# A change to a kernel

A Trainium2 kernel in raw Bass. Each change is traced through the code before it is run; then its result is given, and at the end why.

## The inputs

From the reference program:

~~~python
kernel_name = 'mk_conv_seq_d2_conv_nchw96_r2_b770cd'
~~~

The reference program's inputs, by name, type and shape:

~~~text
x: float32 [4, 48, 128, 128]
L0_conv_norm1_g: float32 [48]
L0_conv_norm1_b: float32 [48]
L0_conv_qkv_w: float32 [144, 48]
L0_conv_qkv_b: float32 [144]
L0_conv_rpb_table: float32 [225, 4]
L0_conv_proj_w: float32 [48, 48]
L0_conv_proj_b: float32 [48]
L0_conv_norm2_g: float32 [48]
L0_conv_norm2_b: float32 [48]
L0_conv_fc1_w: float32 [192, 48]
L0_conv_fc1_b: float32 [192]
L0_conv_fc2_w: float32 [48, 192]
L0_conv_fc2_b: float32 [48]
L0_conv_rel_idx: int32 [64, 64]
L1_conv_w1: float32 [288, 48]
L1_conv_g1: float32 [288]
L1_conv_b1: float32 [288]
L1_conv_m1: float32 [288]
L1_conv_v1: float32 [288]
L1_conv_wd: float32 [288, 1, 3, 3]
L1_conv_gd: float32 [288]
L1_conv_bd: float32 [288]
L1_conv_md: float32 [288]
L1_conv_vd: float32 [288]
L1_conv_w2: float32 [48, 288]
L1_conv_g2: float32 [48]
L1_conv_b2: float32 [48]
L1_conv_m2: float32 [48]
L1_conv_v2: float32 [48]
~~~

## The kernel

This version passes the check below. Parts that the changes do not touch are left out, as marked.

~~~python
from contextlib import ExitStack
import numpy as np
import concourse.bass as bass
from concourse import mybir
F32 = mybir.dt.float32
I32 = mybir.dt.int32
ALU = mybir.AluOpType
ACT = mybir.ActivationFunctionType
AX_X = mybir.AxisListType.X
P = 128
B, C, H, W = 4, 48, 128, 128
WS, NH = 8, 4
HD = C // NH
NT = WS * WS
EPS = 1e-5
ONE = 64
GW = 64
PAIRS = GW // (2 * WS)
TOK = PAIRS * 2 * NT
GROUPS = B * (H // WS) * (W // GW)
VB = 2 * 2 * (HD + 1)
NB = 96
MID = 112
HID0 = 4 * C
HID1 = 288
PH, PW = 10, 8
PIN, POUT = (PH + 2) * (PW + 2), PH * PW
PC, PR = 8, 13
PATCHES = PC * PR
HALF = PC * PW
SC = HALF + 2
CH = 96
CHUNKS = HID1 // CH
TCH = 32
LOADS = CH // TCH
TAPROW = 32
HALVES = B * 2
STRIPS = GROUPS // 2
UNITS = 24
def wait(eng, sem, n):
    if not isinstance(n, int) or n >= 1:
        eng.wait_ge(sem, n)
def bc(ap, axis, n):
    a = ap.unsqueeze(axis)
# ... lines 45 to 157 stand in the diff
        sem = lambda n: ctx.enter_context(nc.semaphore(n))
        ident = sb("ident", [P, P])
        headmask = sb("headmask", [P, NH])
        eps = sb("eps", [P, 1])
        w_qk = sb("w_qk", [P, 112])
        w_v, w_o = sb("w_v", [P, NB]), sb("w_o", [P, NB])
        qkv_w, qkv_b = sb("qkv_w", [C, 3 * C]), sb("qkv_b", [1, 3 * C])
# ... lines 165 to 171 stand in the diff
        cen2 = [sb(f"cenb{s}", [P, PAIRS, C]) for s in range(2)]
        sq, sq2 = sb("sq", [P, PAIRS, C]), sb("sqb", [P, PAIRS, C])
        xn = [sb(f"xn{s}", [P, PAIRS, C]) for s in range(2)]
        xnT = [sb(f"xnT{s}", [P, TOK]) for s in range(2)]
        qa = [sb(f"qa{s}", [P, TOK]) for s in range(2)]
        ks = sb("ks", [P, TOK])
        kb = [sb(f"kb{s}", [P, 2 * PAIRS, NH, NT]) for s in range(2)]
        vb = [sb(f"vb{s}", [P, 2 * PAIRS * VB + NB - VB]) for s in range(2)]
        top = [sb(f"top{s}", [P, PAIRS * NH]) for s in range(2)]
        prob = [sb(f"prob{s}", [P, PAIRS * NH, NT]) for s in range(2)]
        probT = sb("probT", [P, PAIRS, 2, P])
        rden = sb("rden", [P, 2 * PAIRS, 2])
# ... lines 184 to 195 stand in the diff
        stored = [sem(f"mid_stored{s}") for s in range(2)]
        x_turned, x_copied, sum_done, cen_done, sq_done, var_done, ln_done, rstd_done, xn_done = (
            sem(n) for n in ("x_turned", "x_copied", "sum_done", "cen_done", "sq_done", "var_done", "ln_done",
                             "rstd_done", "xn_done"))
        xnT_ready, xnT_copied, qk_ready, k_copied, q_copied, kb_done = (
            sem(n) for n in ("xnT_ready", "xnT_copied", "qk_ready", "k_copied", "q_copied", "kb_done"))
        v_ready, v_copied, s_ready, top_done, sub_done, exp_done = (
            sem(n) for n in ("v_ready", "v_copied", "s_ready", "top_done", "sub_done", "exp_done"))
        pT_ready, pT_copied, o_ready, rden_done, o_done, oT_ready, oT_copied, y_ready, res_done = (
            sem(n) for n in ("pT_ready", "pT_copied", "o_ready", "rden_done", "o_done", "oT_ready", "oT_copied",
# ... lines 206 to 212 stand in the diff
            for i in range(-2, 6):
                step(i, i % 2)
            with eng.Fori(6, GROUPS - 5, 2) as i:
                step(i, 0)
                step(i + 1, 1)
# ... lines 218 to 232 stand in the diff
                    sp.dma_start(xs[s][:, :], d["x_groups"][g]).then_inc(x_loaded[s], 16)
            def step(i, s):
                load(i + 4, s)
# ... lines 236 to 252 stand in the diff
                                   (x_copied, i + 1), (pT_copied, i - 2), (o_done, i - 2), (q_copied, i)):
                        if has(g):
                            pe.wait_ge(sem, g + 1)
                if has(i):
                    pe.wait_ge(q_copied, i + 1)
                    pe.wait_ge(kb_done, i + 1)
                    wait(pe, sub_done, i)
                    for n in range(2 * PAIRS):
                        if n == 2 * PAIRS - 2 and has(i + 1):
                            pe.wait_ge(xn_done, i + 2)
# ... lines 263 to 265 left out
                        mm = nc.tensor.matmul(ps_s[NT * w:NT * w + NT, p // 2, 256 * (p % 2):256 * (p % 2) + 256],
                                              qa[s][:, NT * n:NT * n + NT], kb[s][:, n, :, :], start=True, stop=True)
                    mm.then_inc(s_ready, 1)
                elif has(i + 1):
                    pe.wait_ge(xn_done, i + 2)
                if has(i + 1):
                    for p in range(PAIRS):
                        mm = nc.tensor.transpose(ps_t[0:C, P * p:P * p + P], xn[1 - s][:, p, :], ident[:, :])
                    mm.then_inc(xnT_ready, 1)
                if has(i - 1):
                    pe.wait_ge(exp_done, i)
                    wait(pe, pT_copied, i - 1)
                    for p in range(PAIRS):
                        for h in range(2):
                            src = prob[1 - s][:, NH * p + 2 * h:NH * p + 2 * h + 2, :]
                            at = 256 * (p % 2) + P * h
                            mm = nc.tensor.transpose(ps_p[:, p // 2, at:at + P], src, ident[:, :])
                    mm.then_inc(pT_ready, 1)
                if has(i):
                    wait(pe, o_done, i - 1)
                if has(i + 2):
                    pe.wait_ge(x_loaded[s], 8 * (i + 2 - s) + 16)
                    wait(pe, res_done, i - 2)
                if has(i):
                    for p in range(PAIRS):
                        mm = nc.tensor.matmul(ps_v[:, C * p:C * p + NB], xnT[s][:, P * p:P * p + P], w_v[:, :],
                                              start=True, stop=True)
                    mm.then_inc(v_ready, 1)
                if has(i + 2):
                    for p in range(PAIRS):
                        mm = nc.tensor.transpose(ps_x[:, C * p:C * p + C], xs[s][:, P * p:P * p + P], ident[0:C, 0:C])
                    mm.then_inc(x_turned, 1)
# ... lines 298 to 305 left out
                if has(i - 2):
                    for p in range(PAIRS):
                        mm = nc.tensor.transpose(ps_t[0:C, P * p:P * p + P], o[:, p, :], ident[:, :])
                    mm.then_inc(oT_ready, 1)
                if has(i - 1):
# ... lines 311 to 313 left out
                    for p in range(PAIRS):
                        for h in range(2):
                            at = VB * (2 * p + h)
                            mm = nc.tensor.matmul(ps_v[:, at:at + NB], probT[:, p, h, :], vb[1 - s][:, at:at + NB],
                                                  start=True, stop=True)
                    mm.then_inc(o_ready, 1)
                if has(i - 2):
                    pe.wait_ge(oT_copied, i - 1)
                    if has(i + 2):
                        pe.wait_ge(x_copied, i + 3)
                    for p in range(PAIRS):
                        mm = nc.tensor.matmul(ps_x[:, C * p:C * p + NB], oT[:, P * p:P * p + P], w_o[:, :],
                                              start=True, stop=True)
                    mm.then_inc(y_ready, 1)
# ... lines 328 to 363 stand in the diff
                    wait(dve, oT_ready, i - 2)
                    for w in range(2):
                        t = slice(NT * w, NT * w + NT)
                        v5 = ps_v[t, 0:2 * PAIRS * VB].rearrange("q (b w h e) -> q b w h e", w=2, h=2, e=HD + 1)
                        nc.vector.reciprocal(rden[t, :, :], v5[:, :, w, :, HD]).then_inc(rden_done, 1)
                    dve.wait_ge(rden_done, 2 * i - 2)
                    for w in range(2):
                        t = slice(NT * w, NT * w + NT)
                        v5 = ps_v[t, 0:2 * PAIRS * VB].rearrange("q (b w h e) -> q b w h e", w=2, h=2, e=HD + 1)
                        last = nc.vector.tensor_tensor(
                            o[t, :, :].rearrange("q p (a h e) -> q (p a) h e", a=2, h=2), v5[:, :, w, :, 0:HD],
                            bc(rden[t, :, :], 3, HD), ALU.mult)
                    last.then_inc(o_done, 1)
                if has(i - 3):
                    dve.wait_ge(y_ready, i - 2)
                    wait(dve, stored[1 - s], 8 * (i - 3 - (1 - s)))
# ... lines 380 to 384 left out
                    nc.vector.tensor_reduce(sums2[1 - s][:, :], m, AX_X, ALU.add).then_inc(sum2_done, 1)
                    dve.wait_ge(sum2_done, i - 2)
                    nc.vector.scalar_tensor_tensor(cen2[1 - s][:, :, :], bc(sums2[1 - s][:, :], 2, C), -1.0 / C, m,
                                                   ALU.mult, ALU.add).then_inc(cen2_done, 1)
# ... lines 389 to 395 left out
                if has(i + 2):
                    dve.wait_ge(x_copied, i + 3)
                    x = xtok[:, bass.ds(i + 2, 1), :, :].rearrange("q g p c -> q (g p) c")
                    nc.vector.tensor_reduce(sums[s][:, :], x, AX_X, ALU.add).then_inc(sum_done, 1)
                    dve.wait_ge(sum_done, i + 3)
                    nc.vector.scalar_tensor_tensor(cen[s][:, :, :], bc(sums[s][:, :], 2, C), -1.0 / C, x,
                                                   ALU.mult, ALU.add).then_inc(cen_done, 1)
                if has(i + 1):
                    dve.wait_ge(k_copied, i + 2)
                    for h in range(NH):
                        last = nc.vector.tensor_scalar(
                            kb[1 - s][ONE:ONE + C, :, h, :], ks[ONE:ONE + C, :].rearrange("q (n m) -> q n m", m=NT),
                            headmask[ONE:ONE + C, h:h + 1], None, ALU.mult)
                    last.then_inc(kb_done, 1)
                if has(i + 2):
                    dve.wait_ge(sq_done, i + 3)
                    nc.vector.tensor_reduce(sq_sums[s][:, :], sq[:, :, :], AX_X, ALU.add).then_inc(var_done, 1)
                if has(i - 3):
                    dve.wait_ge(sq2_done, i - 2)
                    nc.vector.tensor_reduce(sq_sums2[1 - s][:, :], sq2[:, :, :], AX_X, ALU.add).then_inc(var2_done, 1)
            schedule(dve, step)
# ... lines 417 to 423 stand in the diff
                    nc.scalar.activation(xnT[1 - s][0:C, :], ps_t[0:C, :], ACT.Copy).then_inc(xnT_copied, 1)
                if has(i - 1):
                    act.wait_ge(pT_ready, i)
                    nc.scalar.activation(probT[:, :, :, :].rearrange("q p h n -> q (p h n)"),
                                         ps_p[:, :, :].rearrange("q b n -> q (b n)"), ACT.Copy).then_inc(pT_copied, 1)
                if has(i):
                    act.wait_ge(v_ready, i + 1)
                    for h in range(2):
                        for w in range(2):
                            dst = vb[s][NT * h:NT * h + NT, 0:2 * PAIRS * VB].rearrange(
                                "q (b w h e) -> q b w h e", w=2, h=2, e=HD + 1)[:, :, w, h, 0:HD]
                            src = ps_v[NT * w:NT * w + NT, 0:PAIRS * C].rearrange("q (b h e) -> q b h e", h=2, e=HD)
# ... lines 436 to 441 stand in the diff
                if has(i + 1):
                    act.wait_ge(qk_ready, i + 2)
                    wait(act, kb_done, i + 1)
                    nc.scalar.activation(ks[ONE:ONE + C, :], ps_k[ONE:ONE + C, :], ACT.Copy).then_inc(k_copied, 1)
                    nc.scalar.activation(qa[1 - s][ONE:ONE + C, :], ps_k[0:C, :], ACT.Copy).then_inc(q_copied, 1)
                if has(i - 2):
                    act.wait_ge(oT_ready, i - 1)
                    nc.scalar.activation(oT[0:C, :], ps_t[0:C, :], ACT.Copy).then_inc(oT_copied, 1)
                if has(i):
                    act.wait_ge(sub_done, i + 1)
                    nc.scalar.activation(prob[s][:, :, :], prob[s][:, :, :], ACT.Exp).then_inc(exp_done, 1)
                if has(i + 2):
                    act.wait_ge(var_done, i + 3)
                    nc.scalar.activation(lnv[s][:, :], sq_sums[s][:, :], ACT.Ln, bias=eps[:, :], scale=1.0 / C)\
# ... lines 456 to 467 left out
        def _(pool):
            def step(i, s):
                if has(i - 3):
                    pool.wait_ge(cen2_done, i - 2)
                    nc.gpsimd.tensor_tensor(sq2[:, :, :], cen2[1 - s][:, :, :], cen2[1 - s][:, :, :], ALU.mult)\
                        .then_inc(sq2_done, 1)
                if has(i + 2):
                    pool.wait_ge(cen_done, i + 3)
                    nc.gpsimd.tensor_tensor(sq[:, :, :], cen[s][:, :, :], cen[s][:, :, :], ALU.mult).then_inc(sq_done, 1)
                    pool.wait_ge(rstd_done, i + 3)
                    nc.gpsimd.tensor_tensor(xn[s][:, :, :], cen[s][:, :, :], bc(rstd[s][:, :], 2, C), ALU.mult)\
                        .then_inc(xn_done, 1)
                if has(i - 3):
                    pool.wait_ge(rstd2_done, i - 2)
                    nc.gpsimd.tensor_tensor(mid[1 - s][:, :, 0:C], cen2[1 - s][:, :, :], bc(rstd2[1 - s][:, :], 2, C),
                                            ALU.mult).then_inc(mid_done, 1)
            schedule(pool, step)
def mlp(nc, d, block, room, psum, stored, emptied):
    REST = HID0 - P
    with ExitStack() as ctx:
        used = [0]
        def sb(name, shape):
            size = int(np.prod(shape[1:]))
            at, used[0] = used[0], used[0] + size
            t = room[0:shape[0], at:at + size]
            if len(shape) == 2:
                return t
            axes = "abc"[:len(shape) - 1]
            return t.rearrange(f"q ({' '.join(axes)}) -> q {' '.join(axes)}", **dict(zip(axes, shape[1:])))
        sem = lambda n: ctx.enter_context(nc.semaphore(n))
        ident = sb("ident2", [P, P])
# ... lines 499 to 505 left out
        mid = [sb(f"midb{s}", [P, 2, PAIRS, MID]) for s in range(2)]
# ... lines 507 to 511 left out
        ps_t, ps_h, ps_y = psum[:, 0:2, :], psum[:, 2:5, :], psum[:, 5:7, :]
        fixed, w_loaded, w_bias, w_ready = sem("m_fixed"), sem("m_loaded"), sem("m_bias"), sem("m_ready")
        loaded = [sem(f"mid_loaded{s}") for s in range(2)]
        gelu_done, y_done = emptied
        turned, ln_copied, x_copied, hid_ready, y_ready = (
            sem(n) for n in ("m_turned", "m_ln_copied", "m_x_copied", "m_hid_ready", "m_y_ready"))
# ... lines 518 to 528 left out
        def _(sp):
            sp.wait_ge(fixed, 1)
            for dst, src in ((ident[:, :], d["ident"]), (fc1[:, :], d["fc1_wT"]), (g[:, :], d["n2_g"]), (b[:, :], d["n2_b"]),
                             (w2[:, 0:C], d["fc2_wT"][0:P, :]), (w2r[0][0:REST, 0:C], d["fc2_wT"][P:HID0, :]),
                             (w2r[1][REST:P, 0:C], d["fc2_wT"][P:HID0, :]), (b1[:, :], d["fc1_b"][0:P, :]),
                             (b1r[0:REST, :], d["fc1_b"][P:HID0, :]), (b1r[REST:P, :], d["fc1_b"][P:HID0, :]),
                             (b2c[0:C, :], d["fc2_b"]), (b2c[ONE:ONE + C, :], d["fc2_b"])):
                sp.dma_start(dst, src).then_inc(w_loaded, 16)
            def load(j, s):
                if has(j):
                    wait(sp, turned, j - 1)
                    sp.dma_start(mid[s][:, :, :, :].rearrange("q k p e -> q k (p e)"),
                                 d["mid_strips"][j]).then_inc(loaded[s], 16)
            def step(j, s):
                load(j + 3, 1 - s)
                if has(j - 1):
                    sp.wait_ge(y_done, j)
                    for k in range(2):
                        x0 = (GW + 1) * k
                        sp.dma_start(d["img_strips"][:, j - 1, :, x0:x0 + GW + 1], y[1 - s][64 * k:64 * k + C, :, k:k + GW + 1])\
                            .then_inc(stored[1 - s], 16)
            load(0, 0)
            load(1, 1)
            schedule(sp, step)
# ... lines 553 to 617 left out
        def _(act):
            act.wait_ge(w_ready, 2)
            def step(j, s):
                if has(j + 1):
                    act.wait_ge(turned, j + 2)
                    nc.scalar.activation(lnT[1 - s][0:C, :, :].rearrange("q k t -> q (k t)"),
                                         ps_t[0:C, :, :].rearrange("q k t -> q (k t)"), ACT.Copy).then_inc(ln_copied, 1)
                if has(j):
                    for k in range(3):
                        act.wait_ge(hid_ready, 3 * j + k + 1)
                        nc.scalar.activation(hid[s][:, k, :], ps_h[:, k, :], ACT.Gelu,
                                             bias=(b1r if k == 2 else b1)[:, 0:1]).then_inc(gelu_done, 1)
            schedule(act, step)
def conv(nc, d):
    with ExitStack() as ctx:
        sb = lambda n, s: ctx.enter_context(nc.sbuf_tensor(n, s, F32))
        sem = lambda n: ctx.enter_context(nc.semaphore(n))
        ident = sb("ident3", [P, P])
        eps = sb("eps3", [P, 1])
# ... lines 637 to 647 left out
        mats = [sb(f"mats{s}", [PIN + 1, TCH, POUT]) for s in range(LOADS)]
        h2T = [[sb(f"h2T{s}{k}", [P, 5 * POUT]) for k in range(2)] for s in range(2)]
        y = sb("yc", [P, PR * PH, PC // 2 * PW])
        psum = ctx.enter_context(nc.psum_tensor("psum2", [P, 8, 512], F32))
        ring = [psum[:, s, :] for s in range(4)]
        ps_t = [psum[:, 4 + k, :] for k in range(2)]
        ps_y = [psum[:, 6 + s, :] for s in range(2)]
        fixed, w_loaded, root, w_ready = sem("c_fixed"), sem("c_loaded"), sem("c_root"), sem("c_ready")
# ... lines 656 to 658 left out
        turned, copied = sem("c_turned"), sem("c_copied")
# ... lines 660 to 702 left out
        block = ctx.enter_context(nc.Block(name="mlp_conv"))
# ... lines 704 to 749 left out
        def _(sp):
            for s in range(LOADS):
                sp.dma_start(mats[s][:, :, :], d["conv_mats"][s]).then_inc(mats_loaded[s], 16)
        mlp(nc, d, block, room, psum, img_stored, (mlp_gelu, mlp_done))
        @block.sync
        def _(sp):
            for s in range(2):
                sp.wait_ge(img_stored[s], 32 * (STRIPS // 2))
            def load_half(b, hx, h):
                for j in range(PR):
                    slot, nth = place_of(j)
                    wait(sp, cut, PR * h + nth)
                    lo, hi, off = piece_rows(j)
                    sp.dma_start(piece[slot][:, off:off + hi - lo, :],
                                 d["img_images"][:, b, lo:hi, HALF * hx:HALF * hx + SC]).then_inc(piece_loaded[slot], 16)
            def chunk(b, hx, c, last):
                k = number(b, hx, c)
                if c == CHUNKS - 1 and more(b, hx):
                    load_half(b + hx, 1 - hx, 2 * b + hx + 1)
                if not last:
                    for s in range(LOADS):
                        sp.wait_ge(unit_ready, UNITS * (2 * k + 1) + UNITS // LOADS * (s + 1))
                        sp.dma_start(mats[s][:, :, :], d["conv_mats"][LOADS * ((c + 1) % CHUNKS) + s])\
                            .then_inc(mats_loaded[s], 16)
                if c == CHUNKS - 1:
                    sp.wait_ge(y_done, NSTEP * (k + 1))
                    for r in range(2):
                        sp.dma_start(d["out"][4 * b + 2 * hx + r], y[64 * r:64 * r + C, 0:H, :].rearrange("c y x -> c (y x)"))\
                            .then_inc(y_stored, 16)
            schedule(sp, lambda: None, chunk)
            sp.wait_ge(y_stored, 32 * HALVES + 32)
        @block.tensor
        def _(pe):
# ... lines 783 to 801 left out
            def chunk(b, hx, c, last):
# ... lines 803 to 818 left out
                for n in range(NSTEP + 1):
# ... lines 820 to 829 left out
                    if n >= 1:
# ... lines 831 to 834 left out
                        for r in range(2):
                            mm = nc.tensor.matmul(ps_y[(n - 1) % 2][64 * r:64 * r + 64, 0:POUT * m], w2[:, c, :],
# ... lines 837 to 840 left out
        def _(act):
            act.wait_ge(w_loaded, 16 * 19)
            nc.scalar.activation(e["t"], e["v"], ACT.Sqrt, bias=eps[0:C, :]).then_inc(root, 1)
            nc.scalar.activation(q["t"][:, :], q["v"][:, :], ACT.Sqrt, bias=eps[0:CH, :]).then_inc(root, 1)
            nc.scalar.activation(c2["t"][:, :], c2["v"][:, :], ACT.Sqrt, bias=eps[:, :]).then_inc(root, 1)
            def units(k2, expand):
                for j in range(0, UNITS, 2):
                    act.wait_ge(unit_ready, UNITS * k2 + j + 1)
                    evacuate(True, j, expand).then_inc(unit_act, 1)
            def chunk(b, hx, c, last):
                k = number(b, hx, c)
                units(2 * k + 1, False)
                if not last:
                    units(2 * k + 2, True)
                for n in range(NSTEP):
                    m = STEPS[n][2]
                    for r in range(2):
                        act.wait_ge(turned, 2 * (NSTEP * k + n) + r + 1)
                        nc.scalar.activation(h2T[n % 2][r][0:CH, 0:POUT * m], ps_t[r][0:CH, 0:POUT * m], ACT.Copy)\
                            .then_inc(copied, 1)
            def first():
                units(0, True)
                for s in range(2):
                    act.wait_ge(img_stored[s], 32 * (STRIPS // 2))
            schedule(act, first, chunk)
        @block.vector
        def _(dve):
            dve.wait_ge(root, 3)
            for t, v in ((e, 1), (q, 1), (c2, 1)):
                last = nc.vector.reciprocal(t["v"][...], t["t"][...])
            last.then_inc(w_ready, 1)
            dve.wait_ge(w_ready, 1)
            for t in (e, q, c2):
                last = nc.vector.tensor_tensor(t["t"][...], t["v"][...], t["g"][...], ALU.mult)
            last.then_inc(w_ready, 1)
            dve.wait_ge(w_ready, 2)
# ... lines 877 to 879 left out
            nc.vector.tensor_tensor(w2[0:CH, :, 0:C], w2[0:CH, :, 0:C], bc(q["t"][:, :], 1, CHUNKS), ALU.mult)\
                .then_inc(w_ready, 1)
            dve.wait_ge(w_ready, 3)
            for t in (e, c2):
                last = nc.vector.tensor_tensor(t["b"][...], t["b"][...], t["m"][...], ALU.subtract)
            last.then_inc(w_ready, 1)
            dve.wait_ge(w_ready, 4)
            nc.vector.tensor_copy(w1[ONE:ONE + 1, :, :], h1[0:1, CHUNKS:2 * CHUNKS, 0:CH]).then_inc(w_ready, 1)
            def next_piece(j, h):
                slot, _ = place_of(j)
# ... lines 890 to 897 left out
            def add(n, b, hx, c, k):
                pc, a, m = STEPS[n]
                dve.wait_ge(y_ready, NSTEP * k + n + 1)
                rows = slice(PH * a, PH * (a + m))
                cols = slice(PW * pc, PW * pc + PW)
                dst = y[:, rows, cols]
                src = ps_y[n % 2][:, 0:POUT * m].rearrange("q (r x) -> q r x", x=PW)
                if c == 0:
                    if n == 0:
                        dve.wait_ge(y_stored, 32 * (2 * b + hx) + 32)
                    for r in range(2):
# ... lines 909 to 911 left out
                        last = nc.vector.tensor_tensor(
                            y[t, rows, cols].rearrange("q (j r) x -> q j r x", j=m),
                            ps_y[n % 2][t, 0:POUT * m].rearrange("q (j r x) -> q j r x", j=m, x=PW), x, ALU.add)
                    last.then_inc(y_done, 1)
                elif c == CHUNKS - 1:
                    nc.vector.scalar_tensor_tensor(dst, src, c2["b"][:, 0:1], dst, ALU.add, ALU.add).then_inc(y_done, 1)
                else:
                    nc.vector.tensor_tensor(dst, src, dst, ALU.add).then_inc(y_done, 1)
            def chunk(b, hx, c, last):
# ... lines 921 to 926 left out
                if not last:
                    units(2 * k + 2, True)
                for n in range(NSTEP + 1):
                    if n >= 1:
                        add(n - 1, b, hx, c, k)
            def first():
                units(0, True)
                for s in range(2):
                    dve.wait_ge(img_stored[s], 32 * (STRIPS // 2))
            assert UNITS // 2 + 1 == PR
            schedule(dve, first, chunk)
def block_program(nc, d):
    d["mid_strips"] = d["tok_mid"].rearrange("(j k) q e -> j q k e", k=2)
# ... lines 940 to 947 stand in the diff
    places = np.zeros((TAPROW + 1, POUT, P), np.float32)
    for r in range(PH):
        for c in range(PW):
            for t in range(9):
                places[t, r * PW + c, (r + t // 3) * (PW + 2) + c + t % 3] = 1
    places[TAPROW, :, PIN] = 1
    return places
def head_mask():
    mask = np.zeros((P, NH), np.float32)
    for h in range(NH):
        mask[ONE + HD * h:ONE + HD * (h + 1), h] = 1
    return mask
def kernel(**inputs):
# ... lines 961 to 966 left out
    arrays = {
# ... lines 968 to 970 left out
        "table": L0("rpb_table"), "rel_idx": L0("rel_idx").reshape(NT * NT),
        "proj_wT": L0("proj_w").T, "proj_b": L0("proj_b").reshape(1, C),
# ... lines 973 to 975 left out
        "w1T": L1("w1").T, "wd": L1("wd").reshape(HID1, 9).T, "w2T": L1("w2").T,
        "ident": np.eye(P, dtype=np.float32), "headmask": head_mask(), "places": tap_places(),
        "number": np.arange(2 * P, dtype=np.float32).reshape(2, P).T,
    }
    for k, bn in (("1", "bn1"), ("2", "bn2")):
        for n in "gbmv":
            arrays[f"{bn}_{n}"] = L1(n + k)
    for n in ("gd", "bd", "md", "vd"):
        arrays[n] = L1(n)
    arrays = {f"in_{n}": np.ascontiguousarray(a) for n, a in arrays.items()}
# ... lines 986 to 992 stand in the diff
    block_program(nc, d)
    got = run_bass_kernel_spmd(nc, [arrays], core_ids=[0]).results[0]["out"]
    return got.reshape(halves).transpose(0, 3, 4, 1, 2, 5).reshape(B, C, H, W)
~~~

## The check

Each version is built for the chip and then run in the instruction-level simulator with its race detector on. The run must end, and the outputs must be finite and agree with the reference within bounds. A version can fail by a data race, a semaphore race, a deadlock, NaN or inf, wrong values, a read of memory that it has not written, or a refusal by the build. The simulator fills memory that was never written with NaN and refuses most reads of bytes that still belong to an earlier tile.

## Change 1, to the kernel above

~~~diff
--- before.py
+++ after.py
@@ -45,113 +45,136 @@
     shape = list(a.shape)
     shape[axis] = n
     return a.broadcast_to(shape)
-def prepare_conv(nc, d):
+def prepare_tables(nc, d, block, scratch, psum, kb):
+    rows = d["table"].shape[0]
     half = POUT // 2
-    with ExitStack() as ctx:
-        sb = lambda n, s: ctx.enter_context(nc.sbuf_tensor(n, s, F32))
-        sem = lambda n: ctx.enter_context(nc.semaphore(n))
-        places = sb("places", [P, 2, half, P])
-        taps = sb("taps", [P, HID1])
-        gd, vd, md, bd = (sb(n, [P, HID1]) for n in ("gd", "vd", "md", "bd"))
-        sd, shift = sb("sd", [P, HID1]), sb("shift", [P, HID1])
-        eps = sb("eps_d", [P, 1])
-        mats = sb("mats", [P, HID1, POUT])
-        banks = [ctx.enter_context(nc.psum_tensor(f"pm{j}", [P, 512], F32)) for j in range(4)]
-        loaded, cleared, eps_set = sem("d_loaded"), sem("d_cleared"), sem("d_eps")
-        root, scaled = sem("d_root"), sem("d_scaled")
-        mat_ready, copied_v, copied_a, stored = sem("mat_ready"), sem("mat_cv"), sem("mat_ca"), sem("mat_stored")
-        K = TAPROW + 1
-        block = ctx.enter_context(nc.Block(name="prepare_conv"))
-        @block.sync
-        def _(sp):
-            sp.wait_ge(cleared, 1)
-            sp.dma_start(taps[0:9, :], d["wd"]).then_inc(loaded, 16)
-            sp.dma_start(places[0:K, :, :, :], d["places"].rearrange("k (a o) i -> k a o i", a=2)).then_inc(loaded, 16)
-            for t, n in ((gd, "gd"), (vd, "vd"), (md, "md"), (bd, "bd")):
-                sp.dma_start(t[0:K, :], d[n].partition_broadcast(K)).then_inc(loaded, 16)
-            sp.wait_ge(copied_v, half)
-            sp.wait_ge(copied_a, half)
-            for u in range(HID1 // TCH):
-                sp.dma_start(d["conv_mats"][u], mats[0:PIN + 1, u * TCH:(u + 1) * TCH, :]).then_inc(stored, 16)
-            sp.wait_ge(stored, 16 * (HID1 // TCH))
-        @block.vector
-        def _(dve):
-            nc.vector.memset(taps[:, :], 0.0).then_inc(cleared, 1)
-            nc.vector.memset(eps[:, :], EPS).then_inc(eps_set, 1)
-            dve.wait_ge(root, 1)
-            nc.vector.reciprocal(vd[0:K, :], sd[0:K, :]).then_inc(scaled, 1)
-            dve.wait_ge(scaled, 1)
-            nc.vector.tensor_tensor(sd[0:K, :], vd[0:K, :], gd[0:K, :], ALU.mult).then_inc(scaled, 1)
-            dve.wait_ge(scaled, 2)
-            nc.vector.tensor_tensor(md[0:K, :], md[0:K, :], sd[0:K, :], ALU.mult).then_inc(scaled, 1)
-            nc.vector.tensor_tensor(taps[0:9, :], taps[0:9, :], sd[0:9, :], ALU.mult).then_inc(scaled, 1)
-            dve.wait_ge(scaled, 4)
-            nc.vector.tensor_tensor(shift[0:K, :], bd[0:K, :], md[0:K, :], ALU.subtract).then_inc(scaled, 1)
-            dve.wait_ge(scaled, 5)
-            nc.vector.tensor_copy(taps[TAPROW:K, :], shift[0:1, :]).then_inc(scaled, 1)
-            for j in range(0, POUT, 2):
-                dve.wait_ge(mat_ready, j + 1)
-                nc.vector.tensor_copy(mats[:, :, j], banks[j % 4][:, 0:HID1]).then_inc(copied_v, 1)
-        @block.scalar
-        def _(act):
-            act.wait_ge(loaded, 96)
-            act.wait_ge(eps_set, 1)
-            nc.scalar.activation(sd[0:K, :], vd[0:K, :], ACT.Sqrt, bias=eps[0:K, :]).then_inc(root, 1)
-            for j in range(1, POUT, 2):
-                act.wait_ge(mat_ready, j + 1)
-                nc.scalar.activation(mats[:, :, j], banks[j % 4][:, 0:HID1], ACT.Copy).then_inc(copied_a, 1)
-        @block.tensor
-        def _(pe):
-            pe.wait_ge(loaded, 96)
-            pe.wait_ge(scaled, 6)
-            for j in range(POUT):
-                if j >= 4:
-                    pe.wait_ge(copied_a if j % 2 else copied_v, (j - 4) // 2 + 1)
-                nc.tensor.matmul(banks[j % 4][:, 0:HID1], places[0:K, j // half, j % half, :], taps[0:K, :],
-                                 start=True, stop=True).then_inc(mat_ready, 1)
-def prepare_bias(nc, d):
-    rows = d["table"].shape[0]
-    with ExitStack() as ctx:
-        sb = lambda n, s, t=F32: ctx.enter_context(nc.sbuf_tensor(n, s, t))
-        sem = lambda n: ctx.enter_context(nc.semaphore(n))
-        ids, idsf = sb("ids", [P, NT, NT], I32), sb("idsf", [P, NT, NT])
-        table, number = sb("table", [P, 2, NH]), sb("number", [P, 2])
-        onehot = sb("onehot", [P, 2, NT, NT])
-        bias = sb("bias", [NT, NH, NT])
-        ps = ctx.enter_context(nc.psum_tensor("ps_bias", [P, 512], F32))
-        cleared, loaded, cast = sem("t_cleared"), sem("t_loaded"), sem("ids_cast")
-        hot, looked_up, copied, stored = sem("hot"), sem("looked_up"), sem("b_copied"), sem("b_stored")
-        block = ctx.enter_context(nc.Block(name="prepare_bias"))
-        @block.sync
-        def _(sp):
-            sp.wait_ge(cleared, 1)
-            for dst, src in ((number[:, :], d["number"]), (table[:, 0, :], d["table"][0:P, :]),
-                             (table[0:rows - P, 1, :], d["table"][P:rows, :]),
-                             (ids[:, :, :], d["rel_idx"].partition_broadcast(P))):
-                sp.dma_start(dst, src).then_inc(loaded, 16)
-            sp.wait_ge(copied, 1)
-            sp.dma_start(d["rel_bias"], bias[:, :, :].rearrange("n h m -> n (h m)")).then_inc(stored, 16)
-            sp.wait_ge(stored, 16)
-        @block.vector
-        def _(dve):
-            nc.vector.memset(table[:, :, :], 0.0).then_inc(cleared, 1)
-            dve.wait_ge(loaded, 64)
-            nc.vector.tensor_copy(idsf[:, :, :], ids[:, :, :]).then_inc(cast, 1)
-            dve.wait_ge(cast, 1)
-            for t in range(2):
-                nc.vector.tensor_scalar(onehot[:, t, :, :], idsf[:, :, :], number[:, t:t + 1], None, ALU.is_equal)\
-                    .then_inc(hot, 1)
-            dve.wait_ge(looked_up, 1)
-            nc.vector.tensor_copy(bias[:, :, :], ps[0:NT, 0:NT * NH].rearrange("n (m h) -> n h m", h=NH))\
-                .then_inc(copied, 1)
-        @block.tensor
-        def _(pe):
-            pe.wait_ge(hot, 2)
-            for m in range(NT):
-                for t in range(2):
-                    mm = nc.tensor.matmul(ps[0:NT, m * NH:(m + 1) * NH], onehot[:, t, :, m], table[:, t, :],
-                                          start=(t == 0), stop=(t == 1))
+    ctx = ExitStack()
+    sb = lambda n, s, t=F32: ctx.enter_context(nc.sbuf_tensor(n, s, t))
+    sem = lambda n: ctx.enter_context(nc.semaphore(n))
+    ids = sb("ids", [P, NT * NT], I32)
+    table, number = sb("table", [P, 2, NH]), sb("number", [P, 2])
+    taps = sb("taps", [P, HID1])
+    gd, vd, md, bd = (sb(n, [TAPROW + 1, HID1]) for n in ("gd", "vd", "md", "bd"))
+    sd, shift = sb("sd", [TAPROW + 1, HID1]), sb("shift", [TAPROW + 1, HID1])
+    eps = sb("eps_d", [P, 1])
+    size = [POUT * P, CH * POUT]
+    places = scratch[:, 0:size[0]].rearrange("q (o i) -> q o i", o=POUT)
+    onehot = scratch[:, size[0]:size[0] + 2 * NT * NT].rearrange("q (t n) -> q t n", t=2)
+    idsf = scratch[:, size[0] + 2 * NT * NT:size[0] + 3 * NT * NT]
+    bias = idsf[0:NH, :]
+    mats = [scratch[:, size[0] + size[1] * k:size[0] + size[1] * (k + 1)].rearrange("q (c o) -> q c o", o=POUT)
+            for k in range(2)]
+    cleared, loaded, ids_loaded, cast = sem("t_cleared"), sem("t_loaded"), sem("ids_loaded"), sem("ids_cast")
+    hot, looked_up, copied, stored, kb_loaded = (
+        sem(n) for n in ("hot", "looked_up", "b_copied", "b_stored", "kb_loaded"))
+    root, scaled = sem("d_root"), sem("d_scaled")
+    mat_ready, copied_v, copied_a = sem("mat_ready"), sem("mat_cv"), sem("mat_ca")
+    mats_stored = [sem(f"mat_stored{k}") for k in range(2)]
+    K = TAPROW + 1
+    UNIT = 4
+    NU = POUT // UNIT
+    BLOCKS = NT * NT // 512
+    T_LOADS = 6
+    @block.gpsimd
+    def _(pool):
+        for n, (t, value) in enumerate(((eps[:, :], EPS), (taps[:, :], 0.0), (places[TAPROW:P, :, :], 0.0))):
+            nc.gpsimd.memset(t, value).then_inc(cleared, 1)
+            pool.wait_ge(cleared, n + 1)
+    @block.sync
+    def _(sp):
+        for dst, src in ((ids[:, :], d["rel_idx"].partition_broadcast(P)), (number[:, :], d["number"]),
+                         (table[:, 0, :], d["table"][0:P, :]), (table[0:rows - P, 1, :], d["table"][P:rows, :])):
+            sp.dma_start(dst, src).then_inc(ids_loaded, 16)
+        for t, n in ((gd, "gd"), (vd, "vd"), (md, "md"), (bd, "bd")):
+            sp.dma_start(t[:, :], d[n].partition_broadcast(K)).then_inc(loaded, 16)
+        sp.wait_ge(cleared, 3)
+        sp.dma_start(taps[0:9, :], d["wd"]).then_inc(loaded, 16)
+        sp.dma_start(places[0:K, :, :], d["places"]).then_inc(loaded, 16)
+        sp.wait_ge(copied, BLOCKS)
+        sp.dma_start(d["rel_bias"], bias).then_inc(stored, 16)
+        sp.wait_ge(stored, 16)
+        for s in range(2):
+            for h in range(NH):
+                src = d["rel_bias"][h].rearrange("(n m) -> n m", m=NT)
+                sp.dma_start(kb[s][0:NT, :, h, :], bc(src, 1, 2 * PAIRS)).then_inc(kb_loaded, 16)
+        for c in range(CHUNKS):
+            sp.wait_ge(copied_v, NU // 2 * (c + 1))
+            sp.wait_ge(copied_a, NU // 2 * (c + 1))
+            for u in range(LOADS):
+                sp.dma_start(d["conv_mats"][LOADS * c + u], mats[c % 2][0:PIN + 1, TCH * u:TCH * u + TCH, :])\
+                    .then_inc(mats_stored[c % 2], 16)
+    def mats_free(eng, c):
+        if c == 1:
+            eng.wait_ge(stored, 16)
+        if c >= 2:
+            eng.wait_ge(mats_stored[c % 2], 16 * LOADS * (c // 2))
+    @block.vector
+    def _(dve):
+        dve.wait_ge(ids_loaded, 64)
+        nc.vector.tensor_copy(idsf, ids[:, :]).then_inc(cast, 1)
+        dve.wait_ge(cast, 1)
+        for t in range(2):
+            nc.vector.tensor_scalar(onehot[:, t, :], idsf, number[:, t:t + 1], None, ALU.is_equal).then_inc(hot, 1)
+        dve.wait_ge(root, 1)
+        nc.vector.reciprocal(vd[:, :], sd[:, :]).then_inc(scaled, 1)
+        dve.wait_ge(scaled, 1)
+        nc.vector.tensor_tensor(sd[:, :], vd[:, :], gd[:, :], ALU.mult).then_inc(scaled, 1)
+        dve.wait_ge(scaled, 2)
+        nc.vector.tensor_tensor(md[:, :], md[:, :], sd[:, :], ALU.mult).then_inc(scaled, 1)
+        nc.vector.tensor_tensor(taps[0:9, :], taps[0:9, :], sd[0:9, :], ALU.mult).then_inc(scaled, 1)
+        dve.wait_ge(scaled, 4)
+        nc.vector.tensor_tensor(shift[:, :], bd[:, :], md[:, :], ALU.subtract).then_inc(scaled, 1)
+        dve.wait_ge(scaled, 5)
+        nc.vector.tensor_copy(taps[TAPROW:K, :], shift[0:1, :]).then_inc(scaled, 1)
+        for j in range(0, BLOCKS, 2):
+            dve.wait_ge(looked_up, j + 1)
+            nc.vector.tensor_copy(bias[:, 512 * j:512 * j + 512], psum[0:NH, j, :]).then_inc(copied, 1)
+        for c in range(CHUNKS):
+            mats_free(dve, c)
+            for u in range(NU * c, NU * (c + 1), 2):
+                dve.wait_ge(mat_ready, u + 1)
+                j = UNIT * (u % NU)
+                nc.vector.tensor_copy(mats[c % 2][:, :, j:j + UNIT].rearrange("q c o -> q o c"),
+                                      psum[:, u % 8, 0:UNIT * CH].rearrange("q (o c) -> q o c", c=CH)).then_inc(copied_v, 1)
+    @block.scalar
+    def _(act):
+        act.wait_ge(loaded, 16 * T_LOADS)
+        act.wait_ge(cleared, 1)
+        nc.scalar.activation(sd[:, :], vd[:, :], ACT.Sqrt, bias=eps[0:K, :]).then_inc(root, 1)
+        for j in range(1, BLOCKS, 2):
+            act.wait_ge(looked_up, j + 1)
+            nc.scalar.activation(bias[:, 512 * j:512 * j + 512], psum[0:NH, j, :], ACT.Copy).then_inc(copied, 1)
+        for c in range(CHUNKS):
+            mats_free(act, c)
+            for u in range(NU * c + 1, NU * (c + 1), 2):
+                act.wait_ge(mat_ready, u + 1)
+                j = UNIT * (u % NU)
+                nc.scalar.activation(mats[c % 2][:, :, j:j + UNIT].rearrange("q c o -> q o c"),
+                                     psum[:, u % 8, 0:UNIT * CH].rearrange("q (o c) -> q o c", c=CH), ACT.Copy)\
+                    .then_inc(copied_a, 1)
+    @block.tensor
+    def _(pe):
+        pe.wait_ge(ids_loaded, 64)
+        pe.wait_ge(hot, 2)
+        for j in range(BLOCKS):
+            for t, k in enumerate((P, rows - P)):
+                mm = nc.tensor.matmul(psum[0:NH, j, :], table[0:k, t, :], onehot[0:k, t, 512 * j:512 * j + 512],
+                                      start=(t == 0), stop=(t == 1))
             mm.then_inc(looked_up, 1)
+        pe.wait_ge(loaded, 16 * T_LOADS)
+        pe.wait_ge(scaled, 6)
+        pe.wait_ge(copied, BLOCKS)
+        for u in range(CHUNKS * NU):
+            if u >= 8:
+                pe.wait_ge(copied_a if u % 2 else copied_v, (u - 8) // 2 + 1)
+            c, j = u // NU, UNIT * (u % NU)
+            for k in range(UNIT):
+                mm = nc.tensor.matmul(psum[0:PIN + 1, u % 8, CH * k:CH * k + CH], places[:, j + k, 0:PIN + 1],
+                                      taps[:, CH * c:CH * c + CH], start=True, stop=True)
+            mm.then_inc(mat_ready, 1)
+        pe.wait_ge(copied_a, NU // 2 * CHUNKS)
+        pe.wait_ge(copied_v, NU // 2 * CHUNKS)
+    return ctx, kb_loaded, mats_stored
 def attention(nc, d):
     with ExitStack() as ctx:
         sb = lambda n, s, t=F32: ctx.enter_context(nc.sbuf_tensor(n, s, t))
@@ -165,7 +188,8 @@
         lnrow = sb("lnrow", [1, 3 * C])
         ln_g, ln_b = sb("ln_g", [C, 1]), sb("ln_b", [C, 1])
         xs = [sb(f"xs{s}", [C, TOK]) for s in range(2)]
-        xtok = sb("xtok", [P, GROUPS, PAIRS, C])
+        scratch = sb("scratch", [P, POUT * P + 2 * CH * POUT])
+        xtok = scratch[:, 0:GROUPS * PAIRS * C].rearrange("q (g p c) -> q g p c", g=GROUPS, p=PAIRS)
         sums, sq_sums, lnv, rstd = ([sb(f"{n}{s}", [P, PAIRS]) for s in range(2)] for n in ("sum", "sqs", "lnv", "rstd"))
         sums2, sq_sums2, lnv2, rstd2 = ([sb(f"{n}{s}", [P, PAIRS]) for s in range(2)] for n in ("sumb", "sqsb", "lnvb", "rstdb"))
         cen = [sb(f"cen{s}", [P, PAIRS, C]) for s in range(2)]
@@ -184,12 +208,13 @@
         o = sb("o", [P, PAIRS, C])
         oT = sb("oT", [P, TOK])
         mid = [sb(f"mid{s}", [P, PAIRS, MID]) for s in range(2)]
-        ps_s = ctx.enter_context(nc.psum_tensor("ps_s", [P, 2, 512], F32))
-        ps_p = ctx.enter_context(nc.psum_tensor("ps_p", [P, 2, 512], F32))
-        ps_x = ctx.enter_context(nc.psum_tensor("ps_x", [P, 512], F32))
-        ps_t = ctx.enter_context(nc.psum_tensor("ps_t", [P, 512], F32))
-        ps_k = ctx.enter_context(nc.psum_tensor("ps_k", [P, 512], F32))
-        ps_v = ctx.enter_context(nc.psum_tensor("ps_v", [P, 512], F32))
+        psum = ctx.enter_context(nc.psum_tensor("psum1", [P, 8, 512], F32))
+        ps_s = psum[:, 0:2, :]
+        ps_p = psum[:, 2:4, :]
+        ps_x = psum[:, 4, :]
+        ps_t = psum[:, 5, :]
+        ps_k = psum[:, 6, :]
+        ps_v = psum[:, 7, :]
         w_loaded, fixed, w_bias, w_ready = sem("w_loaded"), sem("fixed"), sem("w_bias"), sem("w_ready")
         ident_put = sem("ident_put")
         x_loaded = [sem(f"x_loaded{s}") for s in range(2)]
@@ -206,7 +231,8 @@
                              "y_ready", "res_done"))
         sum2_done, cen2_done, sq2_done, var2_done, ln2_done, rstd2_done, mid_done = (
             sem(n) for n in ("sum2_done", "cen2_done", "sq2_done", "var2_done", "ln2_done", "rstd2_done", "mid_done"))
-        W_LOADS = 10
+        W_LOADS = 8
+        W_FIXED, FIXED = 3, 26
         def has(g):
             return not isinstance(g, int) or 0 <= g < GROUPS
         def schedule(eng, step):
@@ -218,15 +244,57 @@
             for i in range(GROUPS - 4, GROUPS + 3):
                 step(i, i % 2)
         block = ctx.enter_context(nc.Block(name="attention"))
+        @block.gpsimd
+        def _(pool):
+            constants = [(t[...], 0.0) for t in (w_qk, w_v, w_o)]
+            LOADED_INTO = len(constants)
+            constants += [(t[...], 0.0) for t in (xnT[0], xnT[1], oT, qa[0], qa[1], vb[0], vb[1], kb[0], kb[1], mid[0], mid[1])]
+            constants += [(eps[:, :], EPS)] + [(t[ONE:ONE + 1, :], 1.0) for t in (xnT[0], xnT[1], oT)]
+            for s in range(2):
+                v5 = vb[s][:, 0:2 * PAIRS * VB].rearrange("q (b w h e) -> q b w h e", w=2, h=2, e=HD + 1)
+                constants += [(v5[NT * h:NT * h + NT, :, w, h, HD:HD + 1], 1.0) for h in range(2) for w in range(2)]
+            for n, (t, value) in enumerate(constants):
+                nc.gpsimd.memset(t, value).then_inc(fixed, 1)
+                pool.wait_ge(fixed, n + 1)
+            assert (LOADED_INTO, len(constants)) == (W_FIXED, FIXED)
+        @block.scalar
+        def _(act):
+            act.wait_ge(fixed, W_FIXED)
+            for dst, src in ((ident[:, :], d["ident"]), (headmask[:, :], d["headmask"]), (qkv_w[:, :], d["qkv_wT"]),
+                             (qkv_b[:, :], d["qkv_b"]), (ln_g[:, :], d["n1_g"]), (ln_b[:, :], d["n1_b"]),
+                             (w_o[0:C, 0:C], d["proj_wT"]), (w_o[ONE:ONE + 1, 0:C], d["proj_b"])):
+                act.dma_start(dst, src).then_inc(w_loaded, 16)
+            for s in range(2):
+                act.dma_start(xs[s][:, :], d["x_groups"][s]).then_inc(x_loaded[s], 16)
+        @block.vector
+        def _(dve):
+            dve.wait_ge(fixed, FIXED)
+            dve.wait_ge(w_loaded, 16 * W_LOADS)
+            for s in range(2):
+                last = nc.vector.tensor_copy(qa[s][0:NT, :].rearrange("q (n t) -> q n t", n=2 * PAIRS),
+                                             bc(ident[0:NT, 0:NT], 1, 2 * PAIRS))
+            last.then_inc(ident_put, 1)
+            nc.vector.tensor_scalar(w_qk[0:C, 0:C], qkv_w[:, 0:C], ln_g[:, 0:1], HD ** -0.5, ALU.mult, ALU.mult)\
+                .then_inc(w_ready, 1)
+            nc.vector.tensor_scalar(w_qk[0:C, ONE:ONE + C], qkv_w[:, C:2 * C], ln_g[:, 0:1], None, ALU.mult)\
+                .then_inc(w_ready, 1)
+            nc.vector.tensor_scalar(w_v[0:C, 0:C], qkv_w[:, 2 * C:3 * C], ln_g[:, 0:1], None, ALU.mult)\
+                .then_inc(w_ready, 1)
+            dve.wait_ge(w_bias, 1)
+            nc.vector.tensor_tensor(lnrow[:, :], ps_x[0:1, 0:3 * C], qkv_b[:, :], ALU.add).then_inc(fixed, 1)
+            dve.wait_ge(fixed, FIXED + 1)
+            one = slice(ONE, ONE + 1)
+            nc.vector.tensor_scalar(w_qk[one, 0:C], lnrow[:, 0:C], HD ** -0.5, None, ALU.mult).then_inc(w_ready, 1)
+            nc.vector.tensor_copy(w_qk[one, ONE:ONE + C], lnrow[:, C:2 * C]).then_inc(w_ready, 1)
+            nc.vector.tensor_copy(w_v[one, 0:C], lnrow[:, 2 * C:3 * C]).then_inc(w_ready, 1)
+        @block.tensor
+        def _(pe):
+            pe.wait_ge(w_loaded, 16 * W_LOADS)
+            nc.tensor.matmul(ps_x[0:1, 0:3 * C], ln_b[:, :], qkv_w[:, :], start=True, stop=True).then_inc(w_bias, 1)
+        tables, kb_loaded, mats_stored = prepare_tables(nc, d, block, scratch, psum, kb)
+        ctx.enter_context(tables)
         @block.sync
         def _(sp):
-            sp.wait_ge(fixed, 1)
-            for dst, src in ((ident[:, :], d["ident"]), (headmask[:, :], d["headmask"]), (qkv_w[:, :], d["qkv_wT"]),
-                             (qkv_b[:, :], d["qkv_b"]), (ln_g[:, :], d["n1_g"]), (ln_b[:, :], d["n1_b"]),
-                             (w_o[0:C, 0:C], d["proj_wT"]), (w_o[ONE:ONE + 1, 0:C], d["proj_b"]),
-                             (kb[0][0:NT, :, :, :], bc(d["rel_bias"], 1, 2 * PAIRS)),
-                             (kb[1][0:NT, :, :, :], bc(d["rel_bias"], 1, 2 * PAIRS))):
-                sp.dma_start(dst, src).then_inc(w_loaded, 16)
             def load(g, s):
                 if has(g):
                     wait(sp, x_turned, g - 1)
@@ -236,17 +304,15 @@
                 if has(i - 3):
                     sp.wait_ge(mid_done, i - 2)
                     sp.dma_start(d["tok_mid"][i - 3], mid[1 - s][:, :, :]).then_inc(stored[1 - s], 16)
-            load(0, 0)
-            load(1, 1)
             schedule(sp, step)
             for s in range(2):
                 sp.wait_ge(stored[s], 16 * (GROUPS // 2))
         @block.tensor
         def _(pe):
-            pe.wait_ge(w_loaded, 16 * W_LOADS)
-            nc.tensor.matmul(ps_x[0:1, 0:3 * C], ln_b[:, :], qkv_w[:, :], start=True, stop=True).then_inc(w_bias, 1)
             pe.wait_ge(w_ready, 6)
             pe.wait_ge(ident_put, 1)
+            pe.wait_ge(fixed, FIXED)
+            pe.wait_ge(kb_loaded, 16 * 2 * NH)
             def step(i, s):
                 if isinstance(i, int):
                     for sem, g in ((v_copied, i - 1), (oT_copied, i - 3), (xnT_copied, i), (res_done, i - 3),
@@ -328,36 +394,6 @@
             schedule(pe, step)
         @block.vector
         def _(dve):
-            for t in (w_qk, w_v, w_o, xnT[0], xnT[1], oT, qa[0], qa[1], vb[0], vb[1], kb[0], kb[1], mid[0], mid[1]):
-                nc.vector.memset(t[...], 0.0)
-            nc.vector.memset(eps[:, :], EPS).then_inc(fixed, 1)
-            dve.wait_ge(fixed, 1)
-            for t in (xnT[0], xnT[1], oT):
-                nc.vector.memset(t[ONE:ONE + 1, :], 1.0)
-            for s in range(2):
-                v5 = vb[s][:, 0:2 * PAIRS * VB].rearrange("q (b w h e) -> q b w h e", w=2, h=2, e=HD + 1)
-                for h in range(2):
-                    for w in range(2):
-                        last = nc.vector.memset(v5[NT * h:NT * h + NT, :, w, h, HD:HD + 1], 1.0)
-            last.then_inc(fixed, 1)
-            dve.wait_ge(w_loaded, 16 * W_LOADS)
-            for s in range(2):
-                last = nc.vector.tensor_copy(qa[s][0:NT, :].rearrange("q (n t) -> q n t", n=2 * PAIRS),
-                                             bc(ident[0:NT, 0:NT], 1, 2 * PAIRS))
-            last.then_inc(ident_put, 1)
-            nc.vector.tensor_scalar(w_qk[0:C, 0:C], qkv_w[:, 0:C], ln_g[:, 0:1], HD ** -0.5, ALU.mult, ALU.mult)\
-                .then_inc(w_ready, 1)
-            nc.vector.tensor_scalar(w_qk[0:C, ONE:ONE + C], qkv_w[:, C:2 * C], ln_g[:, 0:1], None, ALU.mult)\
-                .then_inc(w_ready, 1)
-            nc.vector.tensor_scalar(w_v[0:C, 0:C], qkv_w[:, 2 * C:3 * C], ln_g[:, 0:1], None, ALU.mult)\
-                .then_inc(w_ready, 1)
-            dve.wait_ge(w_bias, 1)
-            nc.vector.tensor_tensor(lnrow[:, :], ps_x[0:1, 0:3 * C], qkv_b[:, :], ALU.add).then_inc(fixed, 1)
-            dve.wait_ge(fixed, 3)
-            one = slice(ONE, ONE + 1)
-            nc.vector.tensor_scalar(w_qk[one, 0:C], lnrow[:, 0:C], HD ** -0.5, None, ALU.mult).then_inc(w_ready, 1)
-            nc.vector.tensor_copy(w_qk[one, ONE:ONE + C], lnrow[:, C:2 * C]).then_inc(w_ready, 1)
-            nc.vector.tensor_copy(w_v[one, 0:C], lnrow[:, 2 * C:3 * C]).then_inc(w_ready, 1)
             def step(i, s):
                 if has(i - 2):
                     dve.wait_ge(o_ready, i - 1)
@@ -417,7 +453,6 @@
         @block.scalar
         def _(act):
             nc.scalar.preload_act_table_set("natural_log_exp_and_others")
-            act.wait_ge(fixed, 2)
             def step(i, s):
                 if has(i + 1):
                     act.wait_ge(xnT_ready, i + 2)
@@ -436,6 +471,9 @@
                             last = nc.scalar.activation(dst, src[:, :, h, :], ACT.Copy)
                     last.then_inc(v_copied, 1)
                 if has(i + 2):
+                    if isinstance(i, int) and i == 5:
+                        act.wait_ge(mats_stored[0], 16 * LOADS * 2)
+                        act.wait_ge(mats_stored[1], 16 * LOADS)
                     act.wait_ge(x_turned, i + 3)
                     x = xtok[:, bass.ds(i + 2, 1), :, :].rearrange("q g p c -> q (g p c)")
                     nc.scalar.activation(x, ps_x[:, 0:PAIRS * C], ACT.Copy).then_inc(x_copied, 1)
@@ -940,8 +978,6 @@
     d["tok_mid"] = d["tok_mid"].rearrange("g q (p e) -> g q p e", e=MID)
     d["img_strips"] = d["img_mid"].rearrange("c (j r) x -> c j r x", r=WS)
     d["img_images"] = d["img_mid"].rearrange("c (b y) x -> c b y x", b=B)
-    prepare_conv(nc, d)
-    prepare_bias(nc, d)
     attention(nc, d)
     conv(nc, d)
 def tap_places():
@@ -986,7 +1022,7 @@
     nc = Bacc("TRN2", target_bir_lowering=False, num_devices=1)
     d = {n[3:]: nc.dram_tensor(n, a.shape, mybir.dt.from_np(a.dtype), kind="ExternalInput").ap() for n, a in arrays.items()}
     halves = (B, W // HALF, 2, C, H, HALF // 2)
-    for n, shape in (("conv_mats", (HID1 // TCH, PIN + 1, TCH, POUT)), ("rel_bias", (NT, NH * NT)),
+    for n, shape in (("conv_mats", (HID1 // TCH, PIN + 1, TCH, POUT)), ("rel_bias", (NH, NT * NT)),
                      ("tok_mid", (GROUPS, P, PAIRS * MID)), ("img_mid", (C, B * H, W + 2))):
         d[n] = nc.dram_tensor(n, shape, F32, kind="Internal").ap()
     d["out"] = nc.dram_tensor("out", (B * 4, C, H * HALF // 2), F32, kind="ExternalOutput").ap()
~~~

### Trace

1. Hunks in order.
- `prepare_conv` and `prepare_bias` become `prepare_tables`, run inside the attention block. It uses `scratch`, `ids`, `taps`, `gd/vd/md/bd`, `sd`, `shift`, all eight banks of `psum`, `kb`, and new semaphores.
- `xtok` becomes a view of `scratch`. The six separate PSUM tensors become views of `psum1`: banks 0-1 s, 2-3 p, 4 x, 5 t, 6 k, 7 v.
- `W_LOADS` goes from 10 to 8; `W_FIXED, FIXED = 3, 26` are new.
- Constants move from DVE memsets to Pool. Weight loads and the first two `xs` loads move to the ACT queue. DVE weight preparation and the PE bias matmul move ahead of the tables.
- SP loses its weight loads and `load(0,0)`, `load(1,1)`. PE gains waits on `fixed` and `kb_loaded`.
- ACT loses `wait_ge(fixed, 2)` and gains `mats_stored` waits at i == 5.
- `rel_bias` becomes `(NH, NT*NT)`.

2. Geometry. POUT = 80, so `size = [10240, 7680]` and `scratch` has 25600 floats. `xtok` needs 128*4*48 = 24576, which fits. Relative to 10240, `onehot` is 0..8192, `idsf`/`bias` is 8192..12288, `mats[0]` is 0..7680 and `mats[1]` is 7680..15360.

3. Space. Attention buffers sum to about 41391 floats with `scratch`. The tables add 4096 + 8 + 2 + 288 + 6*288 + 1 = 6123. The total of 47514 floats is about 186 KiB, against roughly 208 KiB usable per the Trainium skill's SBUF page. It fits.

4. Constants count. 3 + 11 + 1 + 3 + 8 = 26, and Pool waits `fixed` n + 1 after each memset. DVE adds number 27 only after `wait_ge(fixed, FIXED)`, so no other increment can meet the earlier waits. `w_o` is one of the first three, so `act.wait_ge(fixed, W_FIXED)` covers its DMAs. The `kb` memsets precede the `kb` DMAs: Pool reaches `cleared` only after `fixed` 26, and SP waits `cleared` 3.

5. Removed waits. Does ACT touch `xnT`, `vb` or `eps` before their memsets? Its first step actions wait on `x_turned`, behind `pe.wait_ge(fixed, FIXED)`. The `Ln` follows `var_done` from DVE, which waited for 26. Closed. Pool writes `mid` on its own engine after its own wait.

6. Does the lookup overwrite `ps_x` (bank 4) before DVE reads it for `lnrow`? The lookup needs `hot` 2. DVE issues those after `dve.wait_ge(fixed, FIXED + 1)`, which the `lnrow` instruction increments. Closed.

7. Lookup. rows = 225, so k is 128 and then 97; `table[0:97, 1, :]` is exactly what is loaded. The eight blocks of 512 go to eight banks, each one group with start on t = 0. `copied` reaches 8 from four DVE and four ACT copies. `bias` overwrites `idsf` only after `looked_up`, which follows `hot` 2. SP waits `copied` 8, stores, waits `stored` 16 and then reads `rel_bias` back. The eight `kb` DMAs give 128 = `16 * 2 * NH`. The layout (h, n*64+m) agrees with `rearrange("(n m) -> n m")`.

8. Conv operands. `loaded` reaches 96 from four broadcasts, `taps` and `places`. The DMAs into `taps[0:9]` and `places[0:33]` follow `sp.wait_ge(cleared, 3)`. `places` rows 32..127 are zeroed and row 32 is then loaded; `taps` is zeroed everywhere. The 128-row contraction therefore reads only written bytes. The DVE chain waits `root`, then `scaled` 1, 2, 4, 5; each read has its wait.

9. Matrix units. UNIT = 4, NU = 20, 60 units. PE at u = 8 waits `copied_v` 1, at u = 9 `copied_a` 1, at u = 31 `copied_a` 12, and at u = 59 `copied_a` 26. Each names the copy of u - 8. The output width is 4*96 = 384 ≤ 512. Four start/stop matmuls share a bank without accumulating, so cleared bits lose nothing.

10. Overlap of `mats`. For c = 0, `mat_ready` 1 comes after all lookup matmuls, and the Trainium skill's TensorE page says matmuls complete in program order; `onehot` is free. For c = 1, `stored` 16 protects `bias`. For c = 2, `mats_stored[0]` 48 is the three DMAs of c = 0, and the next three come only after the copies of c = 2. Closed.

11. Which partitions does each unit write and read? The matmul writes `psum[0:PIN + 1, u % 8, CH * k:CH * k + CH]` with stationary `places[:, j + k, 0:PIN + 1]`. PIN = 12*10 = 120, so partitions 0..120 are written. The copies read `psum[:, u % 8, 0:UNIT * CH]` into `mats[c % 2][:, :, j:j + UNIT]`: 128 partitions, so rows 121..127 are included.

12. Does anything fill rows 121..127 beforehand? Earlier writers of `psum1` are the bias matmul on `ps_x[0:1, ...]` and the lookups on `psum[0:NH, j, :]`, rows 0..3. No memset touches `psum`, and the step matmuls come after this phase on PE. The PSUM page says a matmul sets bits on inactive partitions of a written quadrant but leaves data untouched, so those seven rows keep their fill. The replaced code used the full `places[..., :]` with M = 128 and wrote all 128 partitions of `banks[j % 4][:, 0:HID1]`, so its full-height copies were covered.

13. First occurrence: u = 0, DVE `tensor_copy` from bank 0 after `mat_ready` 1. Its source takes in the NaN fill of rows 121..127; ACT's does the same at u = 1 from bank 1. Do the NaNs reach the output? The stores take only `mats[...][0:PIN + 1, ...]`, and `xtok` is rewritten per group before its reads. They do not.

14. Remaining places. `xtok` group 7 is written at i = 5 after `mats_stored` 96 and 48, matching two and one chunks of three DMAs. Groups 0..6 lie in floats 0..1344, inside `places`, whose last reader precedes `x_turned` on PE. `x_loaded` increments move to ACT for the first load; SP's next load waits `x_turned` 1, so they stay ordered. No wait cycle appears: tables precede steps on PE, DVE, ACT and SP alike.

15. Weighing. Ordering, counts and space all close. One fault is certain on every schedule: the unit copies read seven PSUM partitions that no instruction wrote, because the matmul shrank to 121 rows and the copies stayed at 128. In the simulator those bytes are NaN, so the forecast is NaN on the way at the first matrix copy. The nearest alternative is the same fault reported as an unwritten read. A pass is possible only if a NaN that never reaches an output is tolerated.

Verdict before the run: it produces NaN or inf (chance of passing: 20 in 100).

### Result

The version was refused by the build.

~~~text
AssertionError: Memset output 0 (scratch) accesses 96 partitions starting at partition 32; an SBUF/PSUM operand of a non-DMA instruction must start at partition 0 (up to 128 partitions), 64 (up to 64) or 32 or 96 (up to 32)
  line 981, in block_program: attention(nc, d)
  line 294, in attention: tables, kb_loaded, mats_stored = prepare_tables(nc, d, block, scratch, psum, kb)
  line 78, in prepare_tables: @block.gpsimd
  line 81, in _: nc.gpsimd.memset(t, value).then_inc(cleared, 1)
~~~

## Trying a fix

The build refuses the third memset of the loop in `prepare_tables`. `places` is a view of `scratch`, and `places[TAPROW:P, :, :]` starts at partition 32 with 128 - 32 = 96 partitions; a start at 32 allows at most 32. The change introduced this slice to zero the rows below the tap rows. The repair here zeroes rows 33..127 from a legal start. Start 0 permits all 128 rows in one instruction, so `cleared` still ends at 3, and the DMA into `places[0:K, :, :]` already follows `cleared` 3, so it overwrites the extra zeros in order. The other printed slices that start at `ONE` or `TAPROW` stay within their limits. The patch also mends the separate height mismatch of steps 11 to 13: unit matmuls write `PIN + 1` = 121 partitions, while both copies read 128.

~~~diff
--- before.py
+++ after.py
@@ -78,5 +78,5 @@
     @block.gpsimd
     def _(pool):
-        for n, (t, value) in enumerate(((eps[:, :], EPS), (taps[:, :], 0.0), (places[TAPROW:P, :, :], 0.0))):
+        for n, (t, value) in enumerate(((eps[:, :], EPS), (taps[:, :], 0.0), (places[:, :, :], 0.0))):
             nc.gpsimd.memset(t, value).then_inc(cleared, 1)
             pool.wait_ge(cleared, n + 1)
@@ -135,6 +135,6 @@
                 dve.wait_ge(mat_ready, u + 1)
                 j = UNIT * (u % NU)
-                nc.vector.tensor_copy(mats[c % 2][:, :, j:j + UNIT].rearrange("q c o -> q o c"),
-                                      psum[:, u % 8, 0:UNIT * CH].rearrange("q (o c) -> q o c", c=CH)).then_inc(copied_v, 1)
+                nc.vector.tensor_copy(mats[c % 2][0:PIN + 1, :, j:j + UNIT].rearrange("q c o -> q o c"),
+                                      psum[0:PIN + 1, u % 8, 0:UNIT * CH].rearrange("q (o c) -> q o c", c=CH)).then_inc(copied_v, 1)
     @block.scalar
     def _(act):
@@ -150,6 +150,6 @@
                 act.wait_ge(mat_ready, u + 1)
                 j = UNIT * (u % NU)
-                nc.scalar.activation(mats[c % 2][:, :, j:j + UNIT].rearrange("q c o -> q o c"),
-                                     psum[:, u % 8, 0:UNIT * CH].rearrange("q (o c) -> q o c", c=CH), ACT.Copy)\
+                nc.scalar.activation(mats[c % 2][0:PIN + 1, :, j:j + UNIT].rearrange("q c o -> q o c"),
+                                     psum[0:PIN + 1, u % 8, 0:UNIT * CH].rearrange("q (o c) -> q o c", c=CH), ACT.Copy)\
                     .then_inc(copied_a, 1)
     @block.tensor
~~~

The memset now starts at partition 0 and its count of increments is unchanged. Nothing else touches `places` before `cleared` 3, so the wider memset adds no race. The copies now read exactly the 121 rows the matmuls write, and the stores take exactly those rows. No space is added. The remaining risk is another fault in this large change that the build refusal hid, such as a semaphore order; the recount finds none, so a pass is the likelier end. Chance of passing: 77 in 100.

The patched version passed the check.

The run confirms that the build accepts the memset from partition 0 and that the patched version passes the check; it was not run on a chip. The patch cures the fault for the check and gives up no overlap; it only clears 32 more rows. The two copy hunks were not tested alone, so their need is unproven. Memsets at 32 for 32 rows and at 64 for 64 would also do, with SP's wait for `cleared` 3 raised to 4.

## Why change 1 failed

The deciding rule comes from the message: the start partition of a non-DMA operand limits how many partitions it may span. It is applied as the instruction is built, before any ordering matters.

Before the change the matmul contracted over `places[0:K, ...]` and `taps[0:K, :]` alone, and only `taps` was cleared, in full from partition 0. No instruction had to clear the tail of `places`.

On a chip. The build refuses this version, so no program exists and nothing reaches a chip.

The trace in hindsight. Step 8 is where the trace missed the fault. It took `places` "rows 32..127 are zeroed" as fact and asked only whether the bytes were written, not whether the slice is a legal Pool operand, though `TAPROW` and `P` are both printed. Step 4 likewise counted the `fixed` memsets without looking at their start partitions. Those at `ONE` cover one row and those in `vb` 64 rows from 0 or 64, so they meet the rule.

Steps 11 to 13 named a different matter, and their arithmetic holds: seven partitions are copied that no printed instruction wrote. How the check would report it was not seen, because the build stopped first, and the patched version narrows both copies in the same patch that widens the memset. Step 15 forecast NaN from that fault on every schedule, yet the build error is met before any schedule exists.

To carry over. When a change adds a compute-engine operand that slices partitions from a non-zero start, compute its start and span: by this message, start 32 or 96 allows at most 32 partitions, start 64 at most 64, and no other non-zero start is legal. Do this before tracing semaphores, since a tail clear such as `[TAPROW:P]` fails at the build.
